# A change to a kernel

A Trainium2 kernel in Tile. Each change is traced through the code before it is run; then its result is given, and at the end why.

## The inputs

From the reference program:

~~~python
kernel_name = 'mk_gnn_ffn_d1_gnn_r8_33d9b1'
~~~

The reference program's inputs, by name, type and shape:

~~~text
x: float32 [6250, 512]
src: int32 [106250]
dst: int32 [106250]
L0_gnn_W_l: float32 [512, 512]
L0_gnn_b_l: float32 [512]
L0_gnn_W_r: float32 [512, 512]
L0_gnn_gamma: float32 [512]
L0_gnn_beta: float32 [512]
L0_ffn_Wg1: float32 [512, 16]
L0_ffn_bg1: float32 [16]
L0_ffn_Wg2: float32 [16, 8]
L0_ffn_bg2: float32 [8]
L0_ffn_W1: float32 [8, 512, 256]
L0_ffn_b1: float32 [8, 256]
L0_ffn_g1: float32 [8, 256]
L0_ffn_be1: float32 [8, 256]
L0_ffn_W2: float32 [8, 256, 256]
L0_ffn_b2: float32 [8, 256]
L0_ffn_g2: float32 [8, 256]
L0_ffn_be2: float32 [8, 256]
L0_ffn_W3: float32 [8, 256, 512]
L0_ffn_b3: float32 [8, 512]
~~~

## The kernel

This version passes the check below. Parts that the changes do not touch are left out, as marked.

~~~python
from contextlib import ExitStack
import concourse.bass as bass
import concourse.tile as tile
from concourse import mybir
from concourse.bass import ds
from concourse.masks import make_identity
from concourse._compat import with_exitstack
F32 = mybir.dt.float32
I32 = mybir.dt.int32
AF = mybir.ActivationFunctionType
OP = mybir.AluOpType
AX = mybir.AxisListType
PSUM = bass.MemoryType.PSUM
DRAM = bass.MemoryType.DRAM
P = 128
EPS = 1e-5
OOB = 65536.0
def bcast_rows(ap, n):
    return bass.AP(tensor=ap.tensor, offset=ap.offset, ap=[[0, P], [1, n]])
@with_exitstack
def gnn_moe_kernel(ctx: ExitStack, tc: tile.TileContext, x, src, dst, wlT, b_l, wrT, gamma, beta,
                   wg1, bg1, wg2, bg2, w1, b1, g1T, be1T, w2, b2, g2T, be2T, w3, b3, out):
    nc = tc.nc
    N, D = x.shape
    NE = src.shape[0]
    E, _, H = w1.shape
    GH = wg1.shape[1]
    KD = D // P
    KH = H // P
    NT = -(-N // P)
    NP = NT * P
    BK = 32
    BL = -(-NE // (P * BK))
    NC = BK * BL
    TRASH = NP
    ROWS = TRASH + P
    W = D + 1
    KS = 18
    TG = P // KS
    NG = -(-NT // TG)
    LEN = NC + KS + 1
    assert D == 512 and H == 256 and N < OOB and ROWS < OOB and LEN * P < 1 << 24
    def rows(t):
        return min(P, N - t * P)
    const = ctx.enter_context(tc.tile_pool(name="const", bufs=1))
    dram = ctx.enter_context(tc.tile_pool(name="dram", bufs=1, space=DRAM))
    xn_d = dram.tile([NP, D], F32, name="xn_d")
    agg_d = dram.tile([ROWS, W], F32, name="agg_d")
    d_d = dram.tile([NP, D], F32, name="d_d")
    src_p = dram.tile([LEN, P], I32, name="src_p")
    dst_p = dram.tile([LEN, P], I32, name="dst_p")
    NQ = -(-NT // 7)
    ends = [-(-NT * q // NQ) for q in range(NQ + 1)]
    groups = [list(range(ends[q], ends[q + 1])) for q in range(NQ)]
    GMAX = max(len(g) for g in groups)
    SLOTS = (2 * N + E * (P - 1)) // P
    upto = [min(N, ends[q + 1] * P) for q in range(NQ)]
    done = [max(0, -(-(2 * n - E * (P - 1)) // P)) for n in upto[:-1]] + [SLOTS]
    RW = D + 16
    assert 1 + E <= RW - D
    xs_d = dram.tile([SLOTS + 1, P, RW], F32, name="xs_d")
    z_d = dram.tile([NT // 2, P, D], F32, name="z_d")
    y_d = dram.tile([P * 11, D], F32, name="y_d")
    identx = const.tile([P, P + 2], F32, name="identx")
# ... lines 65 to 68 left out
    ones = const.tile([P, P], F32, name="ones")
    nc.vector.memset(ones, 1.0)
    mhalf = const.tile([P, KD], F32, name="mhalf")
    nc.vector.memset(mhalf, -0.5)
    mr = const.tile([P, NT, 2], F32, name="mr")
    nm = const.tile([P, NT], F32, name="nm")
    bn_a = const.tile([P, D], F32, name="bn_a")
    bn_b = const.tile([P, D], F32, name="bn_b")
    w1s = const.tile([P, KD, E, H], F32, name="w1s")
    w2s = const.tile([P, KH, E, H], F32, name="w2s")
    w3s = const.tile([P, KH, E, D], F32, name="w3s")
    b1s = const.tile([P, E, H], F32, name="b1s")
    b2s = const.tile([P, E, H], F32, name="b2s")
    b3s = const.tile([P, E, D], F32, name="b3s")
    gbe = const.tile([P, E, 4, KH], F32, name="gbe")
    wg1s = const.tile([P, KD, GH], F32, name="wg1s")
    bg1s = const.tile([GH, 1], F32, name="bg1s")
    wg2s = const.tile([GH + 1, E], F32, name="wg2s")
    order = const.tile([P, E], F32, name="order")
    expert = const.tile([P, E], F32, name="expert")
    slot = const.tile([P, SLOTS], F32, name="slot")
    tok = const.tile([P, NT], F32, name="tok")
    lower = const.tile([P, P], F32, name="lower")
    seg = const.tile([P, E, GMAX], F32, name="seg")
    seg2 = const.tile([P, 2, E], F32, name="seg2")
    isrow = const.tile([P, 2], F32, name="isrow")
    mr2 = const.tile([P, NT], F32, name="mr2")
    gts = [const.tile([GH + 1, P], F32, name=f"gts{i}") for i in range(2)]
    def route_numbers(pool):
        ints = []
        for f, pattern, base, mult in ((order, [[-1, E]], E, 0), (expert, [[1, E]], 0, 0),
                                       (slot, [[1, SLOTS]], 0, 0), (tok, [[P, NT]], 0, 1),
                                       (lower, [[1, P]], 0, -1)):
            i = pool.tile(list(f.shape), I32, name=f"ints{len(ints)}")
# ... lines 103 to 118 left out
    with ExitStack() as gnn:
        big = gnn.enter_context(tc.tile_pool(name="big", bufs=1))
        edge = gnn.enter_context(tc.tile_pool(name="edge", bufs=1))
        first = ExitStack()
        prep = first.enter_context(tc.tile_pool(name="prep", bufs=1))
        work = first.enter_context(tc.tile_pool(name="rows", bufs=2))
        ps = gnn.enter_context(tc.tile_pool(name="ps", bufs=2, space=PSUM))
        fix = gnn.enter_context(tc.tile_pool(name="fix", bufs=1, space=PSUM))
        guard = tc.manual_schedule()
        guard.__enter__()
        wl = big.tile([P, KD, D], F32, name="wl")
        wr = big.tile([P, KD, D], F32, name="wr")
        gcol = big.tile([P, 3, KD], F32, name="gcol")
        shift = big.tile([P, D], F32, name="shift")
        sumd, sumq = bn_a, bn_b
        NU = -(-NT // 2)
        pairs = [list(range(2 * u, min(2 * u + 2, NT))) for u in range(NU)]
        X = {}
        def x_load(u):
            xt = work.tile([P, 2, D], F32, name="xt", bufs=6)
            n = sum(rows(t) for t in pairs[u])
            if n < P * len(pairs[u]):
                nc.vector.memset(xt[:, len(pairs[u]) - 1, :], 0.0)
            lo = pairs[u][0] * P
            if n >= P:
                k = n // P
                nc.sync.dma_start(xt[:, :k, :], x[lo:lo + k * P, :].rearrange("(j p) d -> p j d", p=P))
            if n % P:
                nc.sync.dma_start(xt[:n % P, n // P, :], x[lo + n // P * P:lo + n, :])
            X[u] = xt
        dst_i = prep.tile([P, NC], I32, name="dst_i")
        pad_i = prep.tile([P, 2, LEN - NC + P], I32, name="pad_i")
        full, tail = divmod(NE, NC)
# ... lines 152 to 162 left out
        def copied(j, v, p):
            flat = p[:, :].rearrange("a b -> (a b)")
            n, m = divmod(NE, P)
            nc.scalar.dma_start(flat[:n * P].rearrange("(a b) -> a b", b=n), v[:n * P].rearrange("(a b) -> a b", b=n))
            if m:
                nc.scalar.dma_start(flat[n * P:NE].rearrange("(o e) -> o e", o=1), v[n * P:].rearrange("(o e) -> o e", o=1))
            n, m = divmod(LEN * P - NE, P)
            nc.scalar.dma_start(flat[NE:NE + n * P].rearrange("(p e) -> p e", e=n), pad_i[:, j, :n])
            if m:
                nc.scalar.dma_start(flat[NE + n * P:].rearrange("(o e) -> o e", o=1), pad_i[:1, j, :m])
        jrow_i = prep.tile([P, P], I32, name="jrow_i")
        jrow = edge.tile([P, P], F32, name="jrow")
        jrow_p = fix.tile([P, P], F32, name="jrow_p")
        nc.gpsimd.iota(jrow_i, pattern=[[1, P]], base=0, channel_multiplier=0)
        prow_i = prep.tile([P, 1], I32, name="prow_i")
        prow = edge.tile([P, 1], F32, name="prow")
        nc.gpsimd.iota(prow_i, pattern=[[0, 1]], base=0, channel_multiplier=1)
        tile_i = prep.tile([P, TG], I32, name="tile_i")
        nc.gpsimd.iota(tile_i, pattern=[[-KS, TG]], base=0, channel_multiplier=1)
        group_i = prep.tile([P, NG], I32, name="group_i")
        nc.gpsimd.iota(group_i, pattern=[[-TG, NG]], base=0, channel_multiplier=1)
        slot_i = prep.tile([P, TG, KS], I32, name="slot_i")
        nc.gpsimd.iota(slot_i, pattern=[[1, TG], [0, KS]], base=0, channel_multiplier=0)
        numbers = route_numbers(prep)
        NB = NG * TG + 1
# ... lines 188 to 191 left out
        node = prep.tile([P, NB], F32, name="node")
        node_c = prep.tile([P, 1], F32, name="node_c")
        nc.vector.tensor_scalar(node, jrow[:, :NB], float(P), None, op0=OP.mult)
        nc.vector.tensor_scalar(node_c, prow, float(P), None, op0=OP.mult)
        KL = min(KS, -(-KS * rows(NT - 1) // P) + 1)
        room = prep.tile([P, 1], F32, name="room")
        nc.vector.tensor_scalar(room, prow, float(NT - 1), float((KL - KS) * P), op0=OP.is_equal, op1=OP.mult)
        nc.vector.tensor_scalar(room, room, KS * P + 0.5, None, op0=OP.add)
        def within(name, i, n, size):
            behind = prep.tile([P, n], F32, name=f"{name}_b")
            of = prep.tile([P, 2, n], F32, name=f"{name}_of")
            nc.vector.tensor_copy(behind, i)
            nc.vector.tensor_scalar(of[:, 0], behind, 0.0, None, op0=OP.is_ge)
            nc.vector.tensor_scalar(of[:, 1], behind, float(size), None, op0=OP.is_lt)
            nc.vector.tensor_mul(of[:, 0], of[:, 0], of[:, 1])
            nc.vector.tensor_mul(of[:, 1], of[:, 0], behind)
            left = prep.tile([P, 1], F32, name=f"{name}_l")
            nc.vector.tensor_reduce(left, of[:, 1], AX.X, OP.add)
            return of, left
        own, in_tile = within("own", tile_i, TG, KS)
        grp, in_group = within("grp", group_i, NG, TG)
        at_q = prep.tile([P, 2], F32, name="at_q")
# ... lines 214 to 216 left out
        nc.vector.tensor_scalar(at_q, at_q, float(P), None, op0=OP.mult)
        off = prep.tile([P, NG], F32, name="off")
        nc.vector.tensor_scalar(off, jrow[:, :NG], float(TG * P), at_q[:, 1:2], op0=OP.mult, op1=OP.add)
        spread = prep.tile([P, P], F32, name="spread")
# ... lines 221 to 223 left out
        desc = prep.tile([P, 5], F32, name="desc")
        nc.vector.memset(desc, 0.0)
        samp = prep.tile([P, BK], F32, name="samp")
        cmp = prep.tile([P, NB, BK], F32, name="cmp")
        low = prep.tile([P, NB], F32, name="low")
        at_b = prep.tile([P, 1], F32, name="at_b")
        at_i = prep.tile([P, 1], I32, name="at_i")
        blk_i = prep.tile([P, BL], I32, name="blk_i")
        blk = prep.tile([P, BL], F32, name="blk")
        cnt = prep.tile([P, 1], F32, name="cnt")
        first_e = prep.tile([P, 1], F32, name="first_e")
        by_grp = prep.tile([P, NG], F32, name="by_grp")
        begin_i = prep.tile([P, NG], I32, name="begin_i")
        bad_i = edge.tile([P, 1], I32, name="bad_i")
        KO, BY, CAP = KS - 1, 10, P
        tens = prep.tile([P, P // BY + 1], F32, name="tens")
        blocks = prep.tile([P, P // BY + 1], F32, name="blocks")
        after = prep.tile([P, NT], F32, name="after")
        holds = prep.tile([P, 2, CAP], F32, name="holds")
        ov = prep.tile([P, 6], F32, name="ov")
        by_i = edge.tile([P, 1], I32, name="by_i")
        yi = edge.tile([P, BY], I32, name="yi")
        y_at = edge.tile([P, NT], I32, name="y_at")
        nc.vector.tensor_scalar(tens, jrow[:, :P // BY + 1], float(BY), None, op0=OP.mult)
        nc.vector.tensor_scalar(after, jrow[:, :NT], prow[:, 0:1], None, op0=OP.is_gt)
        dcol = edge.tile([P, NG, P], F32, name="dcol")
        scol = edge.tile([P, NG, P], I32, name="scol")
        def sampled():
            nc.vector.tensor_copy(samp, dst_i.rearrange("p (b l) -> p b l", l=BL)[:, :, BL - 1])
            nc.vector.tensor_tensor(cmp, samp[:, None, :].to_broadcast([P, NB, BK]),
                                    node[:, :, None].to_broadcast([P, NB, BK]), op=OP.is_lt)
            nc.vector.tensor_reduce(low, cmp, AX.X, OP.add)
        def block_of():
            pb = ps.tile([P, 1], F32, name="pt")
            nc.tensor.matmul(pb[:NB], low, ones[:, 0:1], start=True, stop=True)
            nc.vector.tensor_scalar(at_b[:NB], pb[:NB], float(BL), None, op0=OP.mult)
            nc.vector.tensor_copy(at_i[:NB], at_b[:NB])
            nc.gpsimd.indirect_dma_start(
                out=blk_i[:NB], out_offset=None, in_=dst_p[:, :],
                in_offset=bass.IndirectOffsetOnAxis(ap=at_i[:NB, 0:1], axis=1))
        def first_of():
            nc.vector.tensor_copy(blk[:NB], blk_i[:NB])
            nc.vector.tensor_scalar(blk[:NB], blk[:NB], node_c[:NB], None, op0=OP.is_lt, op1=OP.add,
                                    accum_out=cnt[:NB])
            nc.vector.tensor_add(first_e[:NB], at_b[:NB], cnt[:NB])
            nc.vector.tensor_scalar(by_grp[:NB], grp[:NB, 0], first_e[:NB], None, op0=OP.mult)
            pb = ps.tile([P, NG], F32, name="pt")
            nc.tensor.matmul(pb, spread[:NB], by_grp[:NB], start=True, stop=True)
            nc.vector.tensor_scalar(by_grp, pb, at_q[:, 0:1], None, op0=OP.add)
            nc.vector.tensor_copy(begin_i, by_grp)
        SL = {}
        def slots_load(g):
            SL[g] = [prep.tile([P, P], I32, name=n, bufs=2) for n in ("sl_d", "sl_s")]
            for tl, p in zip(SL[g], (dst_p, src_p)):
                nc.gpsimd.indirect_dma_start(
                    out=tl, out_offset=None, in_=p[:, :],
                    in_offset=bass.IndirectOffsetOnAxis(ap=begin_i[:, g:g + 1], axis=1))
        def slots_turn(g):
            sl_d, sl_s = SL.pop(g)
            sf = prep.tile([P, 2, P], F32, name="sf", bufs=2)
            nc.vector.tensor_copy(sf[:, 0], sl_d)
            nc.vector.tensor_scalar(sf[:, 0], sf[:, 0], off[:, g:g + 1], None, op0=OP.subtract)
            nc.vector.tensor_copy(sf[:, 1], sl_s)
            pc = ps.tile([P, 2, P], F32, name="pt")
            for j in range(2):
                nc.tensor.transpose(pc[:, j], sf[:, j], ident)
            nc.vector.tensor_copy(dcol[:, g], pc[:, 0])
            nc.vector.tensor_copy(scol[:, g], pc[:, 1])
        def overflow():
            assert NB - 1 == NT
            more, nb, ob, end, at, idx = (ov[:NT, i:i + 1] for i in range(6))
            pb = ps.tile([P, 1], F32, name="pt")
# ... lines 296 to 299 left out
            pb = ps.tile([P, 1], F32, name="pt")
# ... lines 301 to 308 left out
            pb = ps.tile([P, 1], F32, name="pt")
# ... lines 310 to 316 left out
            pr = ps.tile([P, NT], F32, name="pt")
# ... lines 318 to 320 left out
        def checked():
# ... lines 322 to 324 left out
            ends_ = prep.tile([P, 2], F32, name="ends_")
            nc.vector.tensor_copy(ends_[:, 0:1], dst_i[:, NC - 1:])
            nc.vector.tensor_copy(ends_[:, 1:2], dst_i[:, 0:1])
            pb = ps.tile([P, 1], F32, name="pt")
# ... lines 329 to 332 left out
            pu = ps.tile([P, 1], F32, name="pt")
            nc.tensor.matmul(pu, ones, desc[:, 4:5], start=True, stop=True)
            nc.vector.tensor_scalar(bad_i, pu, 0.5, None, op0=OP.is_gt)
        NZ = NT // 2
        XT, Z = {}, {}
        def stats(u):
            for j, t in enumerate(pairs[u]):
                st = work.tile([P, 6], F32, name="st", bufs=4)
                nc.vector.bn_stats(st, X[u][:, j, :])
                nc.vector.bn_aggr(mr[:, t, :], st)
            v = mr[:, pairs[u][0]:pairs[u][-1] + 1, 1]
            nc.vector.tensor_scalar(v, v, EPS, None, op0=OP.add)
            nc.gpsimd.tensor_tensor(v, v, mhalf[:, :len(pairs[u])], op=OP.pow)
        def normed_rows(u):
            lo, hi = pairs[u][0], pairs[u][-1] + 1
            nc.vector.scalar_tensor_tensor(nm[:, lo:hi], mr[:, lo:hi, 0], -1.0, mr[:, lo:hi, 1],
                                           op0=OP.mult, op1=OP.mult)
            for j, t in enumerate(pairs[u]):
                nc.scalar.activation(X[u][:, j, :], X[u][:, j, :], AF.Identity, bias=nm[:, t:t + 1],
                                     scale=mr[:, t, 1:2])
        def rows_store(u):
            lo, n = pairs[u][0] * P, len(pairs[u])
            nc.sync.dma_start(xn_d[lo:lo + n * P, :].rearrange("(j p) d -> p j d", p=P), X[u][:, :n, :])
        def turned(work, rows_, xT=None):
            pt = ps.tile([P, KD, P], F32, name="pt")
            for k in range(KD):
                nc.tensor.transpose(pt[:, k, :], rows_[:, k * P:(k + 1) * P], ident)
            xT = work.tile([P, KD, P], F32, name="xT") if xT is None else xT
            nc.scalar.copy(xT, pt)
            return xT
        def product(p, xT, w, start, stop, part=range(KD)):
            for k in part:
                nc.tensor.matmul(p, xT[:, k, :], w[:, k, :], start=start and k == 0, stop=stop and k == KD - 1)
        near = prep.tile([P, D], F32, name="near")
        def shift_near():
            pz = ps.tile([P, D], F32, name="ph")
            product(pz, XT[0], wr, True, False)
            product(pz, XT[0], wl, False, True)
            nc.scalar.copy(near, pz)
        def shift_of():
            pm = ps.tile([P, D], F32, name="pa")
            nc.tensor.matmul(pm, ones, near, start=True, stop=True)
            nc.scalar.mul(shift, pm, 1.0 / P)
        def late_use(i, u):
            return w3s[:, i, u % 4, :]
        def z_of(u):
            Z[u] = ps.tile([P, D], F32, name="ph")
            product(Z[u], XT.pop(u), wr, True, True)
        def z_store(u):
            zt = late_use(0, u)
            nc.vector.tensor_sub(zt, Z.pop(u), shift)
            nc.sync.dma_start(z_d[u], zt)
# ... lines 385 to 423 left out
        work = second.enter_context(tc.tile_pool(name="chunks", bufs=2))
        def mean_of(cnt):
            rc = work.tile([P, 2], F32, name="rc")
            nc.vector.tensor_scalar(rc[:, 0:1], cnt, 1.0, None, op0=OP.max)
            nc.vector.reciprocal(rc[:, 1:2], rc[:, 0:1])
            return rc[:, 1:2]
        def early(t):
            return t % 2 == 0 and t // 2 < NZ
        def own_load(work, t):
            a = work.tile([P, D], F32, name="xo", bufs=3)
            nc.sync.dma_start(a, z_d[t // 2] if early(t) else xn_d[t * P:(t + 1) * P, :])
            return a
        def summed(work, t, ph, z):
            r = rows(t)
            dt = work.tile([P, D], F32, name="dt", bufs=2)
            if early(t):
                nc.vector.tensor_add(dt, ph, z)
            else:
                nc.vector.tensor_sub(dt, ph, shift)
            sq = fix.tile([P, D], F32, name="sq")
            nc.scalar.activation(sq, dt, AF.Square)
            nc.vector.tensor_add(sumd[:r], sumd[:r], dt[:r])
            nc.vector.tensor_add(sumq[:r], sumq[:r], sq[:r])
            nc.sync.dma_start(d_d[t * P:(t + 1) * P, :], dt)
# ... lines 448 to 465 left out
        SEL, OWN, PH, PA, RC = {}, {}, {}, {}, {}
        def selected(t):
            SEL[t] = work.tile([P, KS, P], F32, name="sel")
            nc.vector.tensor_tensor(SEL[t], jrow_p[:, None, :].to_broadcast([P, KS, P]),
                                    dcol[:, t // TG, (t % TG) * KS:(t % TG + 1) * KS, None].to_broadcast([P, KS, P]),
                                    op=OP.is_equal)
        def counted_edges(t):
            ss = work.tile([P, P], F32, name="ss")
            nc.vector.tensor_reduce(ss, SEL[t].rearrange("p k j -> p j k"), AX.X, OP.add)
            return ss
        def mean_turned(t):
            ag = work.tile([P, D], F32, name="ag", bufs=1)
            nc.scalar.activation(ag, PA.pop(t), AF.Copy, scale=RC.pop(t))
            PA[t] = turned(work, ag)
        def mean_product(t, k):
            if early(t) and k == 0:
                PH[t] = ps.tile([P, D], F32, name="ph")
            product(PH[t], PA[t], wl, early(t), True, [k])
        def own_product(t, k):
            if k == 0:
                PH[t] = ps.tile([P, D], F32, name="ph")
            product(PH[t], OWN[t], wr, True, False, [k])
        def between(t, k):
            if t and k == 2:
                mean_turned(t - 1)
            if k == 3:
                pc = ps.tile([P, 1], F32, name="pt")
# ... lines 493 to 513 left out
        Y = {}
        def y_load(t):
            at = nc.values_load(y_at[0:1, t:t + 1], engines=[mybir.EngineType.SP], min_val=0, max_val=CAP * BY,
                                skip_runtime_bounds_check_because="it is at most CAP * BY")
            Y[t] = work.tile([P, D], F32, name="xy")
            nc.sync.dma_start(Y[t], y_d[ds(at, P), :])
# ... lines 520 to 522 left out
        for j in range(BY):
            xg = work.tile([P, D], F32, name="xg", bufs=10)
# ... lines 525 to 530 left out
        for t in range(NT):
            ss = counted_edges(t)
            PA[t] = ps.tile([P, D], F32, name="pa")
            last = (KS if t < NT - 1 else KL) - 1
            for k in range(last + 1):
                if k < KO:
                    xg = work.tile([P, D], F32, name="xg", bufs=10)
# ... lines 538 to 557 left out
        work = second.enter_context(tc.tile_pool(name="other", bufs=2))
        with tc.If(flag > 0):
            zero = work.tile([P, D], F32, name="zero", bufs=1)
# ... lines 561 to 564 left out
            before = work.tile([P, P], F32, name="before", bufs=1)
            trash = work.tile([P, 1], F32, name="trash", bufs=1)
            trash_i = work.tile([P, 1], I32, name="trash_i", bufs=1)
# ... lines 568 to 570 left out
            with tc.For_i(0, NC, 1) as i:
                dc = work.tile([P, 1], F32, name="fdc", bufs=1)
                di = work.tile([P, 1], I32, name="fdi", bufs=1)
                sc = work.tile([P, 1], I32, name="fsc", bufs=1)
# ... lines 575 to 578 left out
                xg = work.tile([P, D], F32, name="xg")
# ... lines 580 to 582 left out
                pd = ps.tile([P, P], F32, name="pt")
                nc.tensor.transpose(pd, dc.to_broadcast([P, P]), ident)
                res = work.tile([P, W], F32, name="res", bufs=1)
                pa = ps.tile([P, D], F32, name="pa")
                m = work.tile([P, P], F32, name="m", bufs=1)
                nc.vector.tensor_scalar(m, pd, dc, None, op0=OP.is_equal, op1=OP.add, accum_out=res[:, D:])
                earlier = work.tile([P, 2], F32, name="earlier", bufs=1)
                mb = work.tile([P, P], F32, name="mb", bufs=1)
# ... lines 591 to 594 left out
                fx = work.tile([P, 3], F32, name="fx", bufs=1)
                fi = work.tile([P, 1], I32, name="fi", bufs=1)
# ... lines 597 to 607 left out
            for t in range(NT):
                at = work.tile([P, W], F32, name="at")
# ... lines 610 to 612 left out
                ph = ps.tile([P, D], F32, name="ph")
# ... lines 614 to 618 left out
        work = gnn.enter_context(tc.tile_pool(name="nodes", bufs=1))
        sums = ps.tile([P, 2, KD], F32, name="pt")
# ... lines 621 to 624 left out
        mom = work.tile([P, 4, KD], F32, name="mom")
        mean, var, ta, tb = (mom[:, i] for i in range(4))
        nc.vector.tensor_scalar(mom[:, 0:2], sums, 1.0 / N, None, op0=OP.mult)
        nc.vector.tensor_mul(ta, mean, mean)
        nc.vector.tensor_sub(var, var, ta)
        nc.vector.tensor_scalar(var, var, 0.0, EPS, op0=OP.max, op1=OP.add)
        nc.gpsimd.tensor_tensor(var, var, mhalf[:, :KD], op=OP.pow)
        nc.vector.tensor_mul(ta, var, gcol[:, 0])
        nc.vector.tensor_add(var, mean, gcol[:, 2])
        nc.vector.tensor_sub(mean, gcol[:, 2], var)
        nc.vector.tensor_mul(mean, mean, ta)
        nc.vector.tensor_add(tb, gcol[:, 1], mean)
        for v, bn in ((ta, bn_a), (tb, bn_b)):
            pr = ps.tile([P, KD, P], F32, name="pa")
            for k in range(KD):
                nc.tensor.transpose(pr[:, k, :], v[:, k:k + 1].to_broadcast([P, P]), ident)
            nc.scalar.copy(bn.rearrange("p (k q) -> p k q", q=P), pr)
    wts = ctx.enter_context(tc.tile_pool(name="wts", bufs=1))
    sb = ctx.enter_context(tc.tile_pool(name="sb", bufs=2))
    ps = ctx.enter_context(tc.tile_pool(name="ps2", bufs=1, space=PSUM))
    t2s = []
    for i in range(2):
        t2s.append(wts.tile([P, GMAX, RW], F32, name=f"t2{i}"))
    state = wts.tile([P, 2, E], F32, name="state0")
    total = wts.tile([P, 2], F32, name="total0")
    nc.vector.memset(state, 0.0)
    nc.vector.memset(total, 0.0)
    more = wts.tile([P, 1], I32, name="more")
    listed = wts.tile([P, 2, SLOTS], F32, name="listed")
    nc.vector.memset(listed[:, 0], float(SLOTS))
    nc.vector.memset(listed[:, 1], 0.0)
    def no_tokens(a):
        nc.vector.memset(a, 0.0)
        nc.vector.memset(a[:, D:D + 1], OOB)
        return a
    JOBS = {}
    class Step:
        def __init__(self):
            self.mv = sb.tile([P, 3, 3], F32, name="mv", bufs=6)
            self.used = []
        def stats(self, row, a):
            st = sb.tile([P, 6], F32, name=f"st{row}", bufs=3)
            nc.vector.bn_stats(st, a)
            nc.vector.bn_aggr(self.mv[:, row, 0:2], st)
            self.used.append(row)
            return self.mv[:, row, 1:2], self.mv[:, row, 2:3]
        def scales(self):
            if self.used:
                lo, hi = min(self.used), max(self.used) + 1
                assert hi - lo == len(self.used)
                self.part = self.mv[:, lo:hi]
                nc.vector.tensor_scalar(self.part[:, :, 1], self.part[:, :, 1], EPS, None, op0=OP.add)
                nc.gpsimd.tensor_tensor(self.part[:, :, 1], self.part[:, :, 1], mhalf[:, :hi - lo], op=OP.pow)
        def shifts(self):
            if self.used:
                nc.vector.scalar_tensor_tensor(self.part[:, :, 2], self.part[:, :, 0], -1.0,
                                               self.part[:, :, 1], op0=OP.mult, op1=OP.mult)
                self.used = []
    def normed(out_, in_, scale_shift):
        nc.scalar.activation(out_, in_, AF.Identity, bias=scale_shift[1], scale=scale_shift[0])
    tokens, PL = {}, {}
    def token_load(q, j):
        t = groups[q][j]
        r = rows(t)
        xt = sb.tile([P, D], F32, name="xt", bufs=5)
        dt = sb.tile([P, D], F32, name="dt", bufs=3)
        if r < P:
            nc.vector.memset(xt, 0.0)
        nc.sync.dma_start(xt[:r], x[t * P:t * P + r, :])
        nc.sync.dma_start(dt, d_d[t * P:(t + 1) * P, :])
        tokens[q, j] = xt, dt
    def token_scale(q, j):
        dt = tokens[q, j][1]
        nc.vector.tensor_mul(dt, dt, bn_a)
        nc.vector.tensor_add(dt, dt, bn_b)
    def token_shift(q, j):
        t = groups[q][j]
        xt = tokens[q, j][0]
        nc.scalar.activation(xt, xt, AF.Identity, bias=nm[:, t:t + 1], scale=mr2[:, t:t + 1])
    def token_sum(q, j, step):
        t = groups[q][j]
        r = rows(t)
        xt, dt = tokens[q, j]
        nc.vector.scalar_tensor_tensor(xt, dt, 0.0, xt, op0=OP.max, op1=OP.add)
        w = nc.sync.dma_start(out[t * P:t * P + r, :], xt[:r])
        tc.declare_no_dep(w.ins, group="added", reason="rows that no expert has seen yet")
        tokens[q, j] = xt, step.stats(0, xt)
    def token_norm(q, j):
        xt, ss = tokens[q, j]
        normed(t2s[q % 2][:, j, :D], xt, ss)
    def token_turn(q, j):
        pt = ps.tile([P, KD, P], F32, name="pt", bufs=3)
        for k in range(KD):
            nc.tensor.transpose(pt[:, k, :], t2s[q % 2][:, j, k * P:(k + 1) * P], ident)
        tt = sb.tile([P, KD, P], F32, name="tt")
        nc.scalar.copy(tt, pt)
        tokens[q, j] = tt
    def token_gate(q, j):
        tt = tokens.pop((q, j))
        pg = ps.tile([GH, P], F32, name="pg")
        for k in range(KD):
            nc.tensor.matmul(pg, wg1s[:, k, :], tt[:, k, :], start=(k == 0), stop=(k == KD - 1))
        g = gts[j % 2]
        nc.scalar.activation(g[:GH], pg, AF.Gelu, bias=bg1s)
        tokens[q, j] = g
    def token_logits(q, j):
        g = tokens.pop((q, j))
        if j == 0:
            PL[q] = ps.tile([P, GMAX, E], F32, name="pl")
        nc.tensor.matmul(PL[q][:, j, :], g, wg2s, start=True, stop=True)
    def row_scatter(at, rows_):
        st = nc.gpsimd.indirect_dma_start(
            out=xs_d.rearrange("n p c -> (n p) c"), out_offset=bass.IndirectOffsetOnAxis(ap=at, axis=0),
            in_=rows_, in_offset=None, bounds_check=SLOTS * P - 1, oob_is_err=False)
        tc.declare_no_dep(st.ins, group="rows", reason="every row is written once")
        tc.declare_no_dep(st.ins, group="full", reason="a full tile gets no more rows")
        tc.add_to_no_dep_group("rows", st.ins)
    ROUTE, FREE = {}, []
    def free_rows(e):
        free_i, a = FREE[0]
        row_scatter(free_i[:, e:e + 1], a)
    def route(q):
# ... lines 747 to 749 left out
        last = q == NQ - 1
        t2 = t2s[q % 2]
        pl = PL[q]
        def small(name):
            return sb.tile([P, GMAX, E], F32, name=name, bufs=1)[:, :n]
        a, o, m, ahead = small("ga"), small("go"), small("gm"), small("gp")
        mm = sb.tile([P, 2, GMAX, E], F32, name="gmm", bufs=1)[:, :, :n]
        am = sb.tile([P, 2, GMAX, E], F32, name="gam", bufs=1)[:, :, :n]
        s = sb.tile([P, 4, GMAX], F32, name="gs", bufs=1)[:, :, :n]
        cw = t2[:, :n, D + 1:D + 1 + E]
        def wide(v):
            return v[:, :, None].to_broadcast([P, n, E])
        def each(v, k=n):
            return v[:, None, :].to_broadcast([P, k, E])
        for i, l in enumerate((pl[:, :n], a)):
            if i:
# ... lines 766 to 773 left out
        nc.vector.tensor_tensor(s[:, 2:4], s[:, 0:2], s[:, None, 0].to_broadcast([P, 2, n]), op=OP.subtract)
        nc.scalar.activation(s[:, 2:4], s[:, 2:4], AF.Exp)
# ... lines 776 to 778 left out
        nc.vector.tensor_copy(t2[:, :n, D], tok[:, g[0]:g[0] + n])
        nc.vector.memset(t2[:, :, D + 1 + E:], 0.0)
        yield
        pr = ps.tile([P, 2, GMAX, E], F32, name="pl")
# ... lines 783 to 785 left out
        nc.vector.tensor_add(s[:, 0], s[:, 2], s[:, 3])
        nc.vector.reciprocal(s[:, 1], s[:, 0])
        nc.vector.tensor_tensor(s[:, 2:4], s[:, 2:4], s[:, None, 1].to_broadcast([P, 2, n]), op=OP.mult)
        nc.vector.tensor_tensor(am, mm, s[:, 2:4, :, None].to_broadcast([P, 2, n, E]), op=OP.mult)
        nc.vector.tensor_add(cw, am[:, 0], am[:, 1])
        yield
        tot = sb.tile([P, E, GMAX], F32, name="tot", bufs=1)
        inc = sb.tile([P, E, GMAX], F32, name="inc", bufs=1)
        if n < GMAX:
            nc.vector.memset(tot, 0.0)
        nc.vector.tensor_copy(tot[:, :, :n], pr[:, 1, :n].rearrange("p t e -> p e t"))
# ... lines 797 to 800 left out
        f = sb.tile([P, 10, E], F32, name="rf", bufs=1)
        f_i = sb.tile([P, 2, E], I32, name="rf_i", bufs=1)
        rowsum, is_open, b0, b1_, db, ce = f[:, 0], f[:, 1], f[:, 2], f[:, 3], f[:, 4], f[:, 5]
        tiles = f[:, 6:8]
        nc.vector.tensor_add(rowsum, inc[:, :, GMAX - 1], r)
        nc.vector.tensor_scalar(f_i[:, 0], rowsum, float(P - 1), None, op0=OP.add)
        nc.vector.tensor_copy(f_i[:, 1], rowsum)
# ... lines 808 to 811 left out
        new_state = wts.tile([P, 2, E], F32, name=f"state{(q + 1) % 2}")
        new_total = wts.tile([P, 2], F32, name=f"total{(q + 1) % 2}")
        nc.vector.scalar_tensor_tensor(new_state[:, 0], tiles[:, 1], -float(P), rowsum, op0=OP.mult, op1=OP.add)
        kinds = sb.tile([P, 2, E], F32, name="kinds", bufs=1)
        incl = sb.tile([P, 2, E], F32, name="incl", bufs=1)
        excl = sb.tile([P, 2, E], F32, name="excl", bufs=1)
# ... lines 818 to 835 left out
        nc.vector.tensor_tensor(a, a, each(b1_), op=OP.add)
        nc.vector.scalar_tensor_tensor(o, a, float(P), o, op0=OP.mult, op1=OP.add)
        pos = sb.tile([P, 2, GMAX], I32, name="pos")
        pf = sb.tile([P, 2, GMAX], F32, name="pf", bufs=1)
# ... lines 840 to 846 left out
        lo = done[q - 1] if q else 0
        hi = min(SLOTS, 2 * upto[q] // P) if not last else SLOTS
        k = hi - lo
        KM = max((min(SLOTS, 2 * upto[i] // P) if i < NQ - 1 else SLOTS) - (done[i - 1] if i else 0) for i in range(NQ))
        h1 = sb.tile([P, KM, E], F32, name="h1", bufs=1)[:, :k]
        h2 = sb.tile([P, KM, E], F32, name="h2", bufs=1)[:, :k]
        v = sb.tile([P, 3, KM], F32, name="hv", bufs=1)[:, :, :k]
# ... lines 854 to 858 left out
        nc.vector.tensor_tensor(h1, sl, each(ce, k), op=OP.is_ge)
        nc.vector.tensor_tensor(h2, sl, each(end, k), op=OP.is_lt)
        nc.vector.tensor_mul(h1, h1, h2)
        nc.vector.tensor_reduce(v[:, 0], h1, AX.X, OP.add)
        nc.vector.tensor_tensor(h2, h1, each(expert, k), op=OP.mult)
        nc.vector.tensor_reduce(v[:, 1], h2, AX.X, OP.add)
        nc.vector.tensor_tensor(h2, sl, each(ce, k), op=OP.is_equal)
        nc.vector.tensor_tensor(h2, h2, each(db, k), op=OP.mult)
        nc.vector.tensor_tensor(h2, h2, each(base, k), op=OP.add)
# ... lines 868 to 875 left out
        jobs = wts.tile([P, 2, m], I32, name=f"jobs{q}")
        nc.vector.tensor_copy(jobs, listed[:, :, lo:done[q]])
        for p in range(lo, done[q]):
            JOBS[p] = jobs[0:1, 0, p - lo:p - lo + 1], jobs[0:1, 1, p - lo:p - lo + 1]
        nc.vector.tensor_scalar(tiles[:, 1], tiles[:, 0], 1.5, None, op0=OP.is_gt)
        nc.vector.scalar_tensor_tensor(tiles[:, 0], tiles[:, 0], -1.0, db, op0=OP.add, op1=OP.subtract)
        nc.vector.tensor_mul(tiles[:, 0], tiles[:, 0], tiles[:, 1])
        nc.vector.tensor_add(new_state[:, 1], tiles[:, 0], b0)
        state, total = new_state, new_total
        if last:
            yield
            free = sb.tile([P, 3, E], F32, name="free", bufs=1)
            free_i = wts.tile([P, E], I32, name="free_i")
            nc.vector.tensor_scalar(free[:, 0], state[:, 0], -1.0, tok[:, 0:1], op0=OP.add, op1=OP.is_lt)
            nc.vector.tensor_scalar(free[:, 1], state[:, 0], 0.5, None, op0=OP.is_gt)
            nc.vector.tensor_mul(free[:, 0], free[:, 0], free[:, 1])
            nc.vector.tensor_scalar(free[:, 1], state[:, 1], float(P), tok[:, 0:1], op0=OP.mult, op1=OP.add)
            nc.vector.scalar_tensor_tensor(free[:, 2], free[:, 1], -OOB, free[:, 0], op0=OP.add, op1=OP.mult)
            nc.vector.tensor_scalar(free_i, free[:, 2], OOB, None, op0=OP.add)
            nc.vector.tensor_scalar(more, total[:, 1:2], MOST + 0.5, None, op0=OP.is_gt)
            a = no_tokens(t2s[(q + 1) % 2][:, 0, :])
            FREE.append((free_i, a))
    def send_one(q, j, i):
        row_scatter(ROUTE[q][:, i, j:j + 1], t2s[q % 2][:, j, :])
    def send(q, j):
        for i in range(2):
            send_one(q, j, i)
    XE, EV, XT, HN, HT, OE = {}, {}, {}, {}, {}, {}
    PE_, DVE_, ACT_, SP_ = (mybir.EngineType.PE, mybir.EngineType.DVE, mybir.EngineType.Activation,
                            mybir.EngineType.SP)
    def job_load(p):
        sl, e = JOBS[p]
        at = nc.values_load(sl, engines=[SP_], min_val=0, max_val=SLOTS,
                            skip_runtime_bounds_check_because="a tile's number, or SLOTS")
        xe = sb.tile([P, RW], F32, name="xe", bufs=4)
        ld = nc.sync.dma_start(xe, xs_d[ds(at, 1)].rearrange("o p c -> p (o c)"))
        tc.add_to_no_dep_group("full", ld.ins)
        XE[p] = xe
    def job_turn(p):
        xe = XE.pop(p)
        e = nc.values_load(JOBS[p][1], engines=[PE_, DVE_, ACT_], min_val=0, max_val=E - 1,
                           skip_runtime_bounds_check_because="an expert's number")
        to = sb.tile([P, 1], I32, name="to", bufs=14)
        cw = sb.tile([P, 1], F32, name="cw", bufs=14)
        nc.vector.tensor_copy(to, xe[:, D:D + 1])
        nc.vector.tensor_copy(cw, xe[:, D + 1:D + 1 + E][:, ds(e, 1)])
        EV[p] = e, to, cw
        pt = ps.tile([P, KD, P], F32, name="pt", bufs=3)
        for k in range(KD):
            nc.tensor.transpose(pt[:, k, :], xe[:, k * P:(k + 1) * P], ident)
        XT[p] = sb.tile([P, KD, P], F32, name="xT")
        nc.scalar.copy(XT[p], pt)
    def layer(p, i, step):
        e = EV[p][0]
        lhs, w, b, kk = (XT, w1s, b1s, KD) if i == 0 else (HT, w2s, b2s, KH)
        lhs = lhs.pop(p)
        pm = ps.tile([P, H], F32, name="pm", bufs=2)
        for k in range(kk):
            nc.tensor.matmul(pm, lhs[:, k, :], w[:, k, ds(e, 1), :].rearrange("p o h -> p (o h)"),
                             start=(k == 0), stop=(k == kk - 1))
        hn = sb.tile([P, H], F32, name=f"hn{i}", bufs=3)
        nc.vector.tensor_add(hn, pm, b[:, ds(e, 1), :].rearrange("p o h -> p (o h)"))
        HN[p] = hn, step.stats(1 + i, hn)
    def layer_norm(p):
        hn, ss = HN[p]
        normed(hn, hn, ss)
    def layer_turn(p, i):
        e = EV[p][0]
        hn, _ = HN.pop(p)
        hT = sb.tile([P, KH, P], F32, name=f"hT{i}")
        pt = ps.tile([P, KD, P], F32, name="pt", bufs=3)
        for k in range(KH):
            nc.tensor.transpose(pt[:, k, :], hn[:, k * P:(k + 1) * P], ident)
        for k in range(KH):
            gb = gbe[:, ds(e, 1), :, k].rearrange("p o j -> p (o j)")
            nc.scalar.activation(hT[:, k, :], pt[:, k, :], AF.Gelu,
                                 bias=gb[:, 2 * i + 1:2 * i + 2], scale=gb[:, 2 * i:2 * i + 1])
        HT[p] = hT
    def job_product(p):
        e = EV[p][0]
        hT = HT.pop(p)
        po = ps.tile([P, D], F32, name="po")
        for k in range(KH):
            nc.tensor.matmul(po, hT[:, k, :], w3s[:, k, ds(e, 1), :].rearrange("p o h -> p (o h)"),
                             start=(k == 0), stop=(k == KH - 1))
        OE[p] = po
    def job_bias(p):
        e = EV[p][0]
        oe = sb.tile([P, D], F32, name="oe", bufs=3)
        nc.vector.tensor_add(oe, OE[p], b3s[:, ds(e, 1), :].rearrange("p o h -> p (o h)"))
        OE[p] = oe
    def job_weigh(p):
        nc.scalar.mul(OE[p], OE[p], EV[p][2])
    def job_out(p):
        _, to, _ = EV.pop(p)
        st = nc.gpsimd.indirect_dma_start(
            out=out[:, :], out_offset=bass.IndirectOffsetOnAxis(ap=to[:, 0:1], axis=0),
            in_=OE.pop(p), in_offset=None, bounds_check=N - 1, oob_is_err=False, compute_op=OP.add)
        tc.add_to_no_dep_group("added", st.ins)
    flat = [(q, j) for q in range(NQ) for j in range(len(groups[q]))]
    seq = []
    entered = let_in = 0
    def at(lag):
        return seq[-1 - lag] if lag < len(seq) else None
    def enter():
        nonlocal entered
        seq.append(flat[entered] if entered < let_in else None)
        entered += seq[-1] is not None
    STEP = {}
    def ahead(i):
        def late_one(k, f):
            if i >= k:
                f(*flat[i - k])
        if i >= 3 and flat[i - 3] in tokens:
            token_logits(*flat[i - 3])
        token_scale(*flat[i])
        if i:
            STEP[i - 1].shifts()
        late_one(1, token_norm)
        token_shift(*flat[i + 1])
        STEP[i] = Step()
        token_sum(*flat[i], STEP[i])
        STEP[i].scales()
        late_one(1, token_turn)
        late_one(2, token_gate)
    loaded = 0
    sent = set()
    def loads(n):
        nonlocal loaded
        while loaded < n and next(q for q in range(NQ) if loaded < done[q]) in sent:
            job_load(loaded)
            loaded += 1
    MOST = SLOTS - 3
    def run(s, prev, lo, hi, moves=False, do=(), late=()):
        def on(lag):
            return lo <= s - lag < hi
        step = Step()
        if moves:
            enter()
            if at(0):
                token_load(*at(0))
        loads(min(s + 4, hi))
        if on(0):
            job_turn(s)
# ... lines 1020 to 1034 left out
        tprev.shifts()
        prev.shifts()
# ... lines 1037 to 1059 left out
    W = {}
    def begin(q):
        W[q] = route(q)
    def part(q):
        return next(W[q], "end") != "end"
    def listed_all(q):
        while part(q):
            pass
        sent.add(q)
    MATH = 7
    def let(q):
        nonlocal let_in
        let_in = sum(len(g) for g in groups[:q + 1])
    with tc.manual_schedule():
# ... lines 1074 to 1078 left out
        for i in range(n0 + 2):
            ahead(i)
            token_load(*flat[i + 3])
            if i == 3:
                no = sb.tile([P, RW], F32, name="xe", bufs=4)
                nc.sync.dma_start(xs_d[SLOTS], no_tokens(no))
        token_logits(*flat[n0 - 1])
        begin(0)
        for i in range(MATH):
            part(0)
        ways = [(j, i) for j in range(n0) for i in range(2)]
        for i in range(n0 + 2, n0 + n1):
# ... lines 1091 to 1101 left out
        STEP[n - 1].shifts()
        token_norm(*flat[n - 1])
        token_shift(*flat[n + 1])
        tprev = Step()
        token_sum(*flat[n], tprev)
        loads(3)
        tprev.scales()
        token_turn(*flat[n - 1])
        token_gate(*flat[n - 2])
        token_scale(*flat[n + 1])
        tprev.shifts()
# ... lines 1113 to 1116 left out
        begin(1)
        part(1)
        part(1)
        seq += [None] * n + flat[n:n + 3]
        normed_one = flat[n]
        entered = n + 3
        let(2)
        prev = Step()
        for q in range(NQ):
            lo = done[q - 1] if q else 0
            n = done[q] - lo
            do = [[] for _ in range(n)]
            late = [[] for _ in range(n)]
            if q + 1 < NQ:
                g = len(groups[q + 1])
                def put(where, i, f, *args):
                    where[min(i, n - 1)].append(lambda: f(*args))
                r = int(q == 1)
                if q:
                    put(do, r, begin, q + 1)
                    for where, i in ((do, 0), (do, 0), (late, 0), (do, 1), (do, 1), (do, 2), (do, 3)):
                        put(where, r + i, part, q + 1)
                    a, b, end = r + 4, r + 10, (11, 12)
                    if q + 2 == NQ:
                        a, b = 3, 9
                else:
                    for where, i in ((late, 0), (do, 1), (do, 1), (do, 2), (do, 2)):
                        put(where, i, part, 1)
                    a, b, end = 3, 5, (4, 5)
                for j in range(g):
# ... lines 1147 to 1164 left out
        prev = Step()
        for s in range(MOST, SLOTS + 10):
            prev = run(s, prev, MOST, SLOTS)
def kernel(**inputs):
# ... lines 1169 to 1172 left out
    E, H = a["L0_ffn_g1"].shape
    def columns(v):
        return v.reshape(E * H // P, P).T
# ... lines 1176 to 1189 left out
    for name, v in args.items():
        v = np.ascontiguousarray(v)
        arrays[f"in_{name}"] = v
        aps.append(nc.dram_tensor(f"in_{name}", v.shape, mybir.dt.from_np(v.dtype), kind="ExternalInput").ap())
    aps.append(nc.dram_tensor("out_0", a["x"].shape, F32, kind="ExternalOutput").ap())
# ... lines 1195 to 1199 left out
~~~

## The check

Each version is built for the chip and then run in the instruction-level simulator with its race detector on. The run must end, and the outputs must be finite and agree with the reference within bounds. A version can fail by a data race, a semaphore race, a deadlock, NaN or inf, wrong values, a read of memory that it has not written, or a refusal by the build. The simulator fills memory that was never written with NaN and refuses most reads of bytes that still belong to an earlier tile. Tile gives a tile its slot at its first write; tiles of one tag take their slots in the order in which the code first writes them, while other ready work may be reordered; a deadlock over slots is found when the kernel is built.

## Change 1, to the kernel above

~~~diff
--- before.py
+++ after.py
@@ -655,8 +655,10 @@
     nc.vector.memset(listed[:, 1], 0.0)
     def no_tokens(a):
         nc.vector.memset(a, 0.0)
-        nc.vector.memset(a[:, D:D + 1], OOB)
+        nc.vector.memset(a[:, D:D + 1].bitcast(I32), int(OOB))
         return a
+    euler = wts.tile([P, GMAX], F32, name="euler")
+    nc.vector.memset(euler, 2.718281828459045)
     JOBS = {}
     class Step:
         def __init__(self):
@@ -673,13 +675,11 @@
                 lo, hi = min(self.used), max(self.used) + 1
                 assert hi - lo == len(self.used)
                 self.part = self.mv[:, lo:hi]
-                nc.vector.tensor_scalar(self.part[:, :, 1], self.part[:, :, 1], EPS, None, op0=OP.add)
-                nc.gpsimd.tensor_tensor(self.part[:, :, 1], self.part[:, :, 1], mhalf[:, :hi - lo], op=OP.pow)
-        def shifts(self):
-            if self.used:
-                nc.vector.scalar_tensor_tensor(self.part[:, :, 2], self.part[:, :, 0], -1.0,
-                                               self.part[:, :, 1], op0=OP.mult, op1=OP.mult)
-                self.used = []
+                mean, var, shift = (self.part[:, :, i] for i in range(3))
+                nc.vector.tensor_scalar(shift, mean, -1.0, None, op0=OP.mult)
+                nc.gpsimd.tensor_scalar(var, var, EPS, None, op0=OP.add)
+                nc.gpsimd.tensor_tensor(var, var, mhalf[:, :hi - lo], op=OP.pow)
+                nc.gpsimd.tensor_tensor(shift, shift, var, op=OP.mult)
     def normed(out_, in_, scale_shift):
         nc.scalar.activation(out_, in_, AF.Identity, bias=scale_shift[1], scale=scale_shift[0])
     tokens, PL = {}, {}
@@ -771,21 +771,21 @@
             nc.vector.tensor_tensor(mm[:, i], o, wide(s[:, 2]), op=OP.is_equal)
             if i == 0:
                 yield
-        nc.vector.tensor_tensor(s[:, 2:4], s[:, 0:2], s[:, None, 0].to_broadcast([P, 2, n]), op=OP.subtract)
-        nc.scalar.activation(s[:, 2:4], s[:, 2:4], AF.Exp)
+        nc.vector.tensor_sub(s[:, 3], s[:, 1], s[:, 0])
+        nc.gpsimd.tensor_tensor(s[:, 3], euler[:, :n], s[:, 3], op=OP.pow)
         if rows(g[-1]) < P:
             nc.vector.tensor_scalar(mm[:, :, n - 1, :], mm[:, :, n - 1, :], isrow[:, 0:1], None, op0=OP.mult)
         nc.vector.tensor_add(m, mm[:, 0], mm[:, 1])
-        nc.vector.tensor_copy(t2[:, :n, D], tok[:, g[0]:g[0] + n])
+        nc.vector.tensor_copy(t2[:, :n, D].bitcast(I32), tok[:, g[0]:g[0] + n])
         nc.vector.memset(t2[:, :, D + 1 + E:], 0.0)
         yield
         pr = ps.tile([P, 2, GMAX, E], F32, name="pl")
         nc.tensor.matmul(pr[:, 0, :n], lower, m, start=True, stop=True)
         nc.tensor.matmul(pr[:, 1, :n], ones, m, start=True, stop=True)
         yield
-        nc.vector.tensor_add(s[:, 0], s[:, 2], s[:, 3])
-        nc.vector.reciprocal(s[:, 1], s[:, 0])
-        nc.vector.tensor_tensor(s[:, 2:4], s[:, 2:4], s[:, None, 1].to_broadcast([P, 2, n]), op=OP.mult)
+        nc.vector.tensor_scalar(s[:, 0], s[:, 3], 1.0, None, op0=OP.add)
+        nc.vector.reciprocal(s[:, 2], s[:, 0])
+        nc.vector.tensor_mul(s[:, 3], s[:, 3], s[:, 2])
         nc.vector.tensor_tensor(am, mm, s[:, 2:4, :, None].to_broadcast([P, 2, n, E]), op=OP.mult)
         nc.vector.tensor_add(cw, am[:, 0], am[:, 1])
         yield
@@ -907,19 +907,17 @@
         sl, e = JOBS[p]
         at = nc.values_load(sl, engines=[SP_], min_val=0, max_val=SLOTS,
                             skip_runtime_bounds_check_because="a tile's number, or SLOTS")
-        xe = sb.tile([P, RW], F32, name="xe", bufs=4)
-        ld = nc.sync.dma_start(xe, xs_d[ds(at, 1)].rearrange("o p c -> p (o c)"))
-        tc.add_to_no_dep_group("full", ld.ins)
-        XE[p] = xe
+        xe = sb.tile([P, D], F32, name="xe", bufs=4)
+        ev = sb.tile([P, RW - D], F32, name="ev", bufs=14)
+        for a, lo, hi in ((xe, 0, D), (ev, D, RW)):
+            ld = nc.sync.dma_start(a, xs_d[ds(at, 1), :, lo:hi].rearrange("o p c -> p (o c)"))
+            tc.add_to_no_dep_group("full", ld.ins)
+        XE[p] = xe, ev
     def job_turn(p):
-        xe = XE.pop(p)
+        xe, ev = XE.pop(p)
         e = nc.values_load(JOBS[p][1], engines=[PE_, DVE_, ACT_], min_val=0, max_val=E - 1,
                            skip_runtime_bounds_check_because="an expert's number")
-        to = sb.tile([P, 1], I32, name="to", bufs=14)
-        cw = sb.tile([P, 1], F32, name="cw", bufs=14)
-        nc.vector.tensor_copy(to, xe[:, D:D + 1])
-        nc.vector.tensor_copy(cw, xe[:, D + 1:D + 1 + E][:, ds(e, 1)])
-        EV[p] = e, to, cw
+        EV[p] = e, ev[:, 0:1].bitcast(I32), ev[:, 1:1 + E][:, ds(e, 1)]
         pt = ps.tile([P, KD, P], F32, name="pt", bufs=3)
         for k in range(KD):
             nc.tensor.transpose(pt[:, k, :], xe[:, k * P:(k + 1) * P], ident)
@@ -989,8 +987,6 @@
         if i >= 3 and flat[i - 3] in tokens:
             token_logits(*flat[i - 3])
         token_scale(*flat[i])
-        if i:
-            STEP[i - 1].shifts()
         late_one(1, token_norm)
         token_shift(*flat[i + 1])
         STEP[i] = Step()
@@ -1032,8 +1028,6 @@
                 token_shift(*at(1))
             if at(2):
                 token_sum(*at(2), step)
-        tprev.shifts()
-        prev.shifts()
         for lag in (2, 5):
             if on(lag):
                 layer_norm(s - lag)
@@ -1080,8 +1074,7 @@
             ahead(i)
             token_load(*flat[i + 3])
             if i == 3:
-                no = sb.tile([P, RW], F32, name="xe", bufs=4)
-                nc.sync.dma_start(xs_d[SLOTS], no_tokens(no))
+                nc.sync.dma_start(xs_d[SLOTS], no_tokens(t2s[1][:, 0, :]))
         token_logits(*flat[n0 - 1])
         begin(0)
         for i in range(MATH):
@@ -1099,7 +1092,6 @@
         n = n0 + n1
         token_logits(*flat[n - 3])
         token_scale(*flat[n])
-        STEP[n - 1].shifts()
         token_norm(*flat[n - 1])
         token_shift(*flat[n + 1])
         tprev = Step()
@@ -1109,7 +1101,6 @@
         token_turn(*flat[n - 1])
         token_gate(*flat[n - 2])
         token_scale(*flat[n + 1])
-        tprev.shifts()
         token_norm(*flat[n])
         token_logits(*flat[n - 2])
         token_gate(*flat[n - 1])
~~~

### Trace

1. The hunks in order.
 - `no_tokens`: writes column D as int32 65536 through a bitcast.
 - New `euler`: `[P, GMAX]` F32 in `wts`, memset to e.
 - `Step.scales`: computes the shift itself, with +EPS, pow and the multiply on gpsimd. `Step.shifts` is gone.
 - `route`: softmax of two by `pow(euler, s1 - s0)`. Column D of `t2` holds int32 token numbers. The normalisation uses planes 0, 2 and 3 of `s`.
 - `job_load`/`job_turn`: `xe` shrinks to `[P, D]`. New tag `ev` `[P, 16]`, bufs=14, replaces `to` and `cw`.
 - Calls of `shifts()` removed in `ahead`, `run` and the lead-in.
 - Filler for `xs_d[SLOTS]` is now built in `t2s[1][:, 0, :]` instead of an `xe` tile.

2. Column D: do all writers and readers agree on int32? Three sources write rows of `xs_d`: `t2[:, :n, D].bitcast(I32)` from `tok`, the `FREE` row through `no_tokens`, and the filler tile through `no_tokens`. All now write integers. `tok` holds whole numbers below 65536, so its conversion is exact. The single printed reader is `ev[:, 0:1].bitcast(I32)`. The scatter and both loads have F32 on each side, so no DMA casts. An integer such as 65536 seen as F32 is a subnormal, neither NaN nor inf, and no arithmetic reads column D: transposes stop at `xe` column 511. In `job_out`, 65536 exceeds `N - 1` by the assertion `N < OOB`, so it is dropped. The bitcast keeps the 4-byte element, so strides stay `RW`. Both sides match.

3. Filler row in `t2s[1]`: who else owns those bytes at `i == 3`? `ahead(3)` calls `token_norm(*flat[2])`, and groups hold about seven tiles, so this is group 0 and goes to `t2s[0]`. The first `token_norm` into `t2s[1]` row 0 comes with group 1, j=0, after the filler DMA in program order. Tile sees a write after the DMA's read and makes ACT wait. `route(1)` later rewrites column D, the weights (`D+1..D+E`) and the rest (`D+1+E:`), so no filler value survives into a sent row. Shape `[P, RW]` equals `xs_d[SLOTS]`. All 528 columns are memset before the DMA. Closed by the program order and the tracked dependency.

4. `scales` on numbers. With `used = [0, 1, 2]`, `part` is `[P, 3, 3]` and `mean, var, shift` are `[P, 3]` with step 3. DVE writes `shift = -mean`. Pool does `var + EPS`, then `var ** -0.5`, then `shift * var`. The result is `-mean * rstd`, the same as the removed `scalar_tensor_tensor`. Operands are SBUF F32, so the rule in the Trainium skill's GPSIMD page against PSUM is not touched. That page warns that consecutive Pool instructions are no barrier between its cores. Here each core reads only the partitions it wrote itself, and Tile tracks the same-tile dependencies as well. The mean plane is read by DVE after `bn_aggr` wrote it. With one row, `lo:hi` is one wide and `mhalf[:, :1]` fits; `mhalf` has KD = 4 columns, enough for 3.

5. Does leaving `used` set make something run twice? `used` was cleared only in `shifts`, so two `scales` on one Step before its `shifts` would already have added EPS twice. In the printed code each lead-in Step gets `scales()` once: `STEP[i].scales()`, `tprev.scales()`. The calls in `run` are partly left out. Within what is printed, nothing repeats.

6. Removed `shifts`: does every reader of column 2 still follow a writer? `ahead(i)` runs `token_norm(flat[i-1])` after `STEP[i-1].scales()` of the previous trip, which wrote the shift. At i=0 there is no norm. The lead-in `token_norm(*flat[n - 1])` follows `STEP[n-1].scales()`, and `token_norm(*flat[n])` follows `tprev.scales()`. In `run`, `layer_norm(s - lag)` follows the place where `shifts` of the previous step stood, so its shift is written a step earlier than before. ACT waits for Pool through Tile. The order holds.

7. Softmax planes. Before: s2 = exp(0) = 1, s3 = exp(s1 - s0), both over their sum. Now: s3 = e^(s1 - s0); s0 = 1 + s3; s2 = 1/s0; s3 = s3·s2. For s0 = 2, s1 = 1: s3 = 0.368, s0 = 1.368, s2 = 0.731, s3 = 0.269, which are the same weights. The old s2 served `wide(s[:, 2])` inside the loop, finished before this; plane 2 is rewritten by the reciprocal before `am` reads `s[:, 2:4]`. The existing `pow` takes base first (`v`, then `mhalf`), so `euler` is rightly in0. The exponent should be at most 0 because s1 is the second maximum, so nothing overflows. `euler[:, :n]` has n ≤ GMAX and was memset before the manual schedule.

8. `ev` lifetime: is 14 enough now that it starts at the load? At step s, `loads(min(s + 4, hi))` loads up to p = s+3, whose slot was that of p-14 = s-11. The final loop ends at s = SLOTS+9, where job SLOTS-1 has lag 10, so `job_out` has a lag of at most 10 if that loop drains every job. `job_out(s-11)` was then traced by step s-1, before this load. Thirteen or fourteen live tiles fit. The exact lag stands in the partly left-out `run`. `xe` at p = s+3 takes the slot of s-1, already transposed in the preceding step. No slot cycle appears.

9. The two loads of one tile: `xs_d[ds(at, 1), :, 0:512]` and `[..., 512:528]` land in 512 and 16 columns, which match. Both loads join "full", so a later scatter is free of them, as for the single load; both still follow earlier scatters. Columns 512..527 of each row are fully defined by the writers in step 2. DMA rows of 64 bytes are slow but legal.

10. The weight operand: `ev[:, 1:1+E][:, ds(e, 1)]` is `[P, 1]`, read by ACT in `job_weigh` with a register offset. `e` is loaded on ACT, and `layer_turn` already uses register-addressed `[P, 1]` bias and scale there. `1 + E <= RW - D` bounds it. ACT's `e` lives a few steps longer, as DVE's already does up to `job_bias`. The address register has a valid owner.

11. Space: `xe` drops 4·64 = 256 bytes, `to` and `cw` go, `ev` adds 14·64 = 896, and `euler` a few dozen. Growth is small.

12. Weighing. The riskiest new access is the long-lived `ev`, reused by a DMA while `job_out` and `job_weigh` still need it. bufs=14 with loads at most three ahead closes it, together with Tile's release dependency. The remaining doubt is in the unprinted part of `run` and register pressure on ACT. No fault was found; the forecast is a pass.

Verdict before the run: it passes the check (chance of passing: 85 in 100).

### Result

The version passed the check. It also gave the right result on a Trainium2 chip.

## Why change 1 passed

A near version was refused by the build:

~~~text
AssertionError: tensor_scalar on nc.gpsimd: op0=add and op1=pow must each be one of bypass, add, subtract, mult, max, min, is_equal, is_gt, is_ge, is_le, is_lt, the Pool engine's TENSOR_SCALAR op set (neuron-cc: NCC_IXCG966 "Instruction engine check failed (Pool)"; a bit-vector op pair is a Vector-engine-only form there, NCC_IBIR766). not_equal and the bit-vector ops run on nc.vector.tensor_scalar; divide, pow, mod and abs_max on neither engine's tensor_scalar
  line 1186, in kernel: gnn_moe_kernel(tc, *aps)
  line 1072, in gnn_moe_kernel: ahead(i)
  line 992, in ahead: STEP[i].scales()
[cut]
~~~

From that version to this one (the hunks that bear on the fault; 5 others are left out):

~~~diff
--- before.py
+++ after.py
@@ -674,7 +676,9 @@
                 assert hi - lo == len(self.used)
                 self.part = self.mv[:, lo:hi]
-                nc.gpsimd.tensor_scalar(self.part[:, :, 1], self.part[:, :, 1], EPS, -0.5, op0=OP.add, op1=OP.pow)
-                nc.gpsimd.scalar_tensor_tensor(self.part[:, :, 2], self.part[:, :, 0], -1.0,
-                                               self.part[:, :, 1], op0=OP.mult, op1=OP.mult)
+                mean, var, shift = (self.part[:, :, i] for i in range(3))
+                nc.vector.tensor_scalar(shift, mean, -1.0, None, op0=OP.mult)
+                nc.gpsimd.tensor_scalar(var, var, EPS, None, op0=OP.add)
+                nc.gpsimd.tensor_tensor(var, var, mhalf[:, :hi - lo], op=OP.pow)
+                nc.gpsimd.tensor_tensor(shift, shift, var, op=OP.mult)
     def normed(out_, in_, scale_shift):
         nc.scalar.activation(out_, in_, AF.Identity, bias=scale_shift[1], scale=scale_shift[0])
~~~

The easiest place to break was the move of the normalisation onto `nc.gpsimd` in `scales`. The near version wrote `nc.gpsimd.tensor_scalar(..., EPS, -0.5, op0=OP.add, op1=OP.pow)`. The build stopped at `STEP[i].scales()`, called from `ahead(i)`, because pow is not in Pool's `tensor_scalar` op set. That rule comes from the message, which names the op pair.

This version splits the work. `nc.gpsimd.tensor_scalar(var, var, EPS, None, op0=OP.add)` uses only add, which the message lists. The power is a `tensor_tensor` with `op=OP.pow` against `mhalf`, the form that the kernel before the change already used in `scales`. The near version's `nc.gpsimd.scalar_tensor_tensor` became a DVE `tensor_scalar` by -1.0 and a Pool `tensor_tensor` with mult. The build had stopped one line earlier, so whether it would refuse that form is not run.

The three Pool instructions run over the same partitions, so each core reads what it wrote itself; the GPSIMD page's hazard between cores needs a different writer.

The near version differs from this one in 5 more hunks, which are left out; the method `shifts` is already gone from it, since `def normed` follows `scales` directly. In column D the printed writers and the reader `ev[:, 0:1].bitcast(I32)` agree, and the filler's `t2s[1]` row is first needed by group 1's `token_norm`.

The trace in hindsight. The forecast was right. Step 4 covers the deciding lines and gets values, cores and memory right, but it never asks whether Pool's `tensor_scalar` takes its op, the point on which the near version was refused. Step 7 checked the operand order, range and extent of the new pow, but did not ask whether Pool takes it; `tensor_tensor` with pow was the form already in use.

Step 11 leaves a number out: it says that "`to` and `cw` go" but does not count their 14 slots each, at least 2·14·4 = 112 bytes, against the 896 bytes of `ev`. Its other figures are right; the growth is smaller than they imply, and if each slot is padded to 32 bytes, `to` and `cw` free the whole 896 and nothing grows.

Steps 5, 6 and 8 rested on left-out lines of `run`; step 8's lag of 10 was inferred from `SLOTS + 10`. The result settles that 14 `ev` slots build without deadlock and that the register-addressed weight on ACT works, on the chip too.

To carry over. When arithmetic moves to `nc.gpsimd`, check each op of the instruction against that engine's set for that instruction form: here pow was refused in `tensor_scalar` but accepted in `tensor_tensor`.
